# A change to a kernel

A Trainium2 kernel in raw Bass. Each change is traced through the code before it is run; then its result is given, and at the end why.

## The inputs

From the reference program:

~~~python
kernel_name = 'mk_sandwich_d1_jaxref_r4_0ae248'
_drawn_inputs = setup_inputs
def setup_inputs(seed: int=0):
    np.random.seed(seed)
    _w = jnp.asarray
    def _L0_attn_setup():
        import jax, jax.numpy as jnp
        import numpy as np
        B, S, D = (4, 512, 256)
        H, K = (16, 64)
        EPS = 0.001
        key = jax.random.key(seed)
        ks = jax.random.split(key, 11)
        s = 0.02
        return {'x': jax.random.normal(ks[0], (B, S, D), jnp.float32), 'Wq': jax.random.normal(ks[1], (D, H, K), jnp.float32) * s, 'bq': jnp.zeros((H, K), jnp.float32), 'Wk': jax.random.normal(ks[2], (D, H, K), jnp.float32) * s, 'bk': jnp.zeros((H, K), jnp.float32), 'Wv': jax.random.normal(ks[3], (D, H, K), jnp.float32) * s, 'bv': jnp.zeros((H, K), jnp.float32), 'Wo': jax.random.normal(ks[4], (H, K, D), jnp.float32) * s, 'bo': jnp.zeros((D,), jnp.float32), 'gamma': jnp.ones((D,), jnp.float32), 'beta': jnp.zeros((D,), jnp.float32)}
    _L0_attn_in = _L0_attn_setup()
    def _L0_ffn_setup():
        import jax, jax.numpy as jnp
        import numpy as np
        DIM = 256
        HIDDEN = 768
        SCALE = 1.0 / 127.0
        def _dequant(w_int, dtype):
            return w_int.astype(dtype) * jnp.asarray(SCALE, dtype)
        key = jax.random.key(seed)
        k_x, k_g, k_u, k_d = jax.random.split(key, 4)
        x = jax.random.normal(k_x, (4, 512, DIM), dtype=jnp.float32)
        w_gate = jax.random.randint(k_g, (HIDDEN, DIM), -127, 128, dtype=jnp.int32)
        w_up = jax.random.randint(k_u, (HIDDEN, DIM), -127, 128, dtype=jnp.int32)
        w_down = jax.random.randint(k_d, (DIM, HIDDEN), -127, 128, dtype=jnp.int32)
        return {'x': x, 'w_gate': w_gate, 'w_up': w_up, 'w_down': w_down}
    _L0_ffn_in = _L0_ffn_setup()
    _d = {'L0_attn_x': _L0_attn_in['x'], 'L0_attn_Wq': _L0_attn_in['Wq'], 'L0_attn_bq': _L0_attn_in['bq'], 'L0_attn_Wk': _L0_attn_in['Wk'], 'L0_attn_bk': _L0_attn_in['bk'], 'L0_attn_Wv': _L0_attn_in['Wv'], 'L0_attn_bv': _L0_attn_in['bv'], 'L0_attn_Wo': _L0_attn_in['Wo'], 'L0_attn_bo': _L0_attn_in['bo'], 'L0_attn_gamma': _L0_attn_in['gamma'], 'L0_attn_beta': _L0_attn_in['beta'], 'L0_ffn_w_gate': _L0_ffn_in['w_gate'], 'L0_ffn_w_up': _L0_ffn_in['w_up'], 'L0_ffn_w_down': _L0_ffn_in['w_down']}
    _x0 = _d['L0_attn_x']
    _d['L0_attn_x'] = jax.random.normal(jax.random.fold_in(jax.random.key(seed), 1), (2, 2048, 256), dtype=_x0.dtype)
    del _x0
    return _d
def setup_inputs(seed=0):
    import zlib
    import numpy as np
    out = dict(_drawn_inputs(seed))
    spreads = {'L0_attn_bq': (0.0, 0.8),
     'L0_attn_bk': (0.0, 2.0),
     'L0_attn_bv': (0.0, 0.349),
     'L0_attn_bo': (0.0, 0.1),
     'L0_attn_gamma': (1.0, 0.2),
     'L0_attn_beta': (0.0, 0.1)}
    factors = {'L0_attn_Wq': 8.0, 'L0_attn_Wk': 8.0, 'L0_attn_Wv': 8.0}
    for name, (base, spread) in spreads.items():
        noise = np.random.default_rng([zlib.crc32(name.encode()), seed]).standard_normal(out[name].shape)
        drawn = base * np.exp(spread * noise) if base else spread * noise
        out[name] = jnp.asarray(drawn.astype(out[name].dtype))
    for name, factor in factors.items():
        out[name] = (out[name] * factor).astype(out[name].dtype)
    return out
~~~

## The kernel

This version passes the check below. Parts that the changes do not touch are left out, as marked.

~~~python
from contextlib import ExitStack
import concourse.bass as bass
from concourse import mybir
P = 128
ALU = mybir.AluOpType
ACT = mybir.ActivationFunctionType
F32 = mybir.dt.float32
F32R = mybir.dt.float32r
F16 = mybir.dt.float16
I32 = mybir.dt.int32
AX_X = mybir.AxisListType.X
EPS_LN = 1e-5
EPS_ATTN = 1e-3
BLK = 512
RING = 4
PROBS = 8
AHEAD = 6
LO_AHEAD = 3
P_SHIFT = 5.545177444479562
LO_SCALE = 2048.0
CHUNKS_AT = (3, 11)
def lo_on_dve(t):
    return t % 8 in (0, 2, 5)
# ... lines 24 to 34 stand in the diff
        ins.then_inc(step, 1)
        dve.wait_ge(step, value + n[0])
    for t in range(tiles):
        ins = nc.vector.bn_stats(stats[:, t], src[:, t])
    then(ins)
    nc.vector.memset(v[:, :], 0.0)
    for t in range(tiles):
        ins = nc.vector.bn_aggr(mv[:, t], stats[:, t])
    then(ins)
    then(nc.vector.tensor_scalar(v[:, :], mv[:, :, 1], eps, None, ALU.add))
    then(nc.vector.tensor_scalar(w[:, :].bitcast(I32), v[:, :].bitcast(I32), 1, None, ALU.logical_shift_right))
    then(nc.vector.tensor_scalar(y[:, :].bitcast(I32), w[:, :].bitcast(I32), -1.0, RSQRT_SEED, ALU.mult, ALU.add))
    for _ in range(3):
        then(nc.vector.tensor_tensor(w[:, :], y[:, :], y[:, :], ALU.mult))
        then(nc.vector.scalar_tensor_tensor(out=w[:, :], in0=w[:, :], scalar=-0.5, in1=v[:, :],
# ... lines 50 to 60 stand in the diff
    DT = D // P
    KT = S // P
    NB = S // BLK
    TB = BLK // P
    STEPS = NB * KT
    AUX = NB + STEPS
    PRO_AUX = 2 * NB + 2 * KT
    PRO = NB * DT + KT * 2
    VW = 2 * K + 1
    DVE_LO, POOL_LO = lo_counts(STEPS - 1)
    HH = H // 2
    with ExitStack() as ctx:
        sb = lambda n, s, d: ctx.enter_context(nc.sbuf_tensor(n, s, d))
        sem = lambda n: ctx.enter_context(nc.semaphore(n))
        ps_score = ctx.enter_context(nc.psum_tensor("ps_score", [P, RING, BLK], F32))
        ps_aux = ctx.enter_context(nc.psum_tensor("ps_aux", [P, 2, BLK], F32))
        ps_ctx = ctx.enter_context(nc.psum_tensor("ps_ctx", [P, 2, BLK], F32))
        qA = [sb(f"q_hilo{u}", [P, S], F32R) for u in range(2)]
        kA = [sb(f"k_hihi{u}", [P, S], F32R) for u in range(2)]
        qB = [sb(f"q_hi_max{u}", [K + 1, S], F32R) for u in range(2)]
        kB = [sb(f"k_lo_one{u}", [K + 1, S], F32R) for u in range(2)]
# ... lines 82 to 95 left out
        ident = sb("ident", [P, P], F32)
# ... lines 97 to 104 left out
        mv = sb("mv", [P, TB, 2], F32)
        small = (stats, mv, *(sb(f"norm{k}", [P, TB], F32) for k in range(3)))
# ... lines 107 to 166 left out
        def walk(eng, prologue, head):
            with eng.Fori(0, B) as b:
                prologue(b)
                with eng.Fori(0, HH - 1) as i:
                    g = eng.snap(b * H + i * 2)
                    n = 0
                    for u in range(2):
                        n = head(b, i * 2, g, u, False, n)
                g = eng.snap(b * H + (H - 2))
                n = 0
                for u in range(2):
                    n = head(b, H - 2, g, u, True, n)
        block = ctx.enter_context(nc.Block())
        @block.sync
        def _(sp):
            sp.sem_inc(slot_full, 16)
            for u in range(2):
                sp.sem_inc(max_row[u], 16)
                sp.sem_inc(ctx_out[u], 16)
                sp.sem_inc(v_kept[u], 16)
            sp.dma_start(ident[:, :], ident_in).then_inc(const_in, 16)
            sp.dma_start(bias[:, :], bqk).then_inc(const_in, 16)
            def load_w(hd, g):
                sp.wait_ge(w_split, g + 1)
                sp.dma_start(w_raw[:, :, :], wqk_src[bass.ds(hd, 1)]).then_inc(w_in, 16)
            def fill(u, g):
                sp.wait_ge(staged, (g + 1) * NB + 1)
                for dst, src in ((qA[u][0:K], hi_st[0:K]), (qA[u][K:P], lo_st[0:K]),
                                 (kA[u][0:K], hi_st[K:P]), (kA[u][K:P], hi_st[K:P]),
                                 (qB[u][0:K], hi_st[0:K]), (kB[u][0:K], lo_st[K:P])):
                    sp.dma_start(dst.bitcast(F32), src).then_inc(slot_full, 16)
            def load_v(b, hd, u):
                sp.dma_start(V[u][:, :, :], v_scratch[bass.ds(b, 1), bass.ds(hd, 1)]).then_inc(v_full[u], 16)
            def max_row_in(u, blk, n):
                sp.wait_ge(negm_ready, n + 1)
                dst = qB[u][K:K + 1, blk * BLK:(blk + 1) * BLK].rearrange("o (p t) -> o p t", t=TB)
                sp.dma_start(dst.bitcast(F32), negm[:, blk % 2, :].bitcast(F32)).then_inc(max_row[blk % 2], 16)
            def prologue(b):
# ... lines 205 to 214 left out
                sp.dma_start(bv_all, bv.rearrange("(o n) -> o n", o=1).to_broadcast([P, H * K])).then_inc(bv_in, 16)
                for k in range(KT * 2):
                    sp.wait_ge(v_ready, b * KT * 2 + k + 1)
                    sp.dma_start(v_dst[bass.ds(b, 1), k % 2, k // 2], v_new[:, k % 2]).then_inc(v_kept[k % 2], 16)
# ... lines 219 to 239 left out
            for u in range(2):
                sp.wait_ge(ctx_out[u], (B * H * NB // 2 + 1) * 16)
        @block.gpsimd
        def _(pool):
# ... lines 244 to 246 left out
            def head(b, i, g, u, last, n):
                for t in range(STEPS):
# ... lines 249 to 252 left out
                    nc.gpsimd.tensor_tensor(p_l[:, r], p_f[:, r], p_h[:, r], ALU.subtract).then_inc(lo_pool, 1)
# ... lines 254 to 256 left out
        def _(act):
            act.sem_inc(exp_done, RING)
            def prologue(b):
# ... lines 260 to 265 left out
                nc.scalar.activation(wvh_v, wv_raw, ACT.Copy).then_inc(wvh_ready, 1)
                for k in range(KT * 2):
# ... lines 268 to 270 left out
                    nc.scalar.activation(v_new[:, k % 2, :, 0:K], vf, ACT.Copy).then_inc(vh_ready, 1)
                    act.wait_ge(vd_ready, b * KT * 2 + k + 1)
                    nc.scalar.activation(v_new[:, k % 2, :, K + 1:VW], vf, ACT.Copy, scale=LO_SCALE).then_inc(v_ready, 1)
            def head(b, i, g, u, last, n):
                for t in range(STEPS):
                    r, bank = t % PROBS, t % RING
# ... lines 277 to 279 left out
                    nc.scalar.activation(p_h[:, r], ps_score[:, bank], ACT.Exp, scale=K ** -0.5).then_inc(exp_done, 1)
# ... lines 281 to 283 left out
        def _(dve):
            dve.sem_inc(pro_free, RING)
            dve.sem_inc(max_read, 2)
            dve.sem_inc(ctx_free, 1)
            dve.sem_inc(w_split, 1)
            dve.sem_inc(staged, 1)
            nc.vector.memset(v_new[:, :, :, K:K + 1], 1.0)
            dve.wait_ge(const_in, 32)
            def split_w(hd, g):
# ... lines 293 to 297 left out
                nc.vector.tensor_tensor(w_l[:, :, :], w_raw[:, :, :], w_h[:, :, :].bitcast(F32),
                                        ALU.subtract).then_inc(w_split, 1)
            def stage(g, chunk, n, bank):
# ... lines 301 to 306 left out
                nc.vector.tensor_scalar(hi_w[:, cols], ps_aux[:, bank], b_col, None, ALU.add).then_inc(hi_ready, 1)
# ... lines 308 to 311 left out
            def maximum(hd, blk, kt, n, m, bank):
                tt, ch = divmod(kt, NB)
                dve.wait_ge(aux_full, n + 1)
                nc.vector.reduce_max(mx[:, blk % 2, tt, ch:ch + 1], ps_aux[:, bank], AX_X).then_inc(max_read, 1)
                if kt == KT - 1:
# ... lines 317 to 320 left out
                    nc.vector.tensor_scalar(negm[:, blk % 2], mrow[:, blk % 2], -1.0, P_SHIFT * K ** 0.5,
                                            ALU.mult, ALU.add).then_inc(negm_ready, 1)
            def low(hd, t):
                if lo_on_dve(t):
                    r = t % PROBS
                    dve.wait_ge(exp_done, hd * STEPS + t + 1 + RING)
                    nc.vector.tensor_tensor(p_l[:, r], p_f[:, r], p_h[:, r], ALU.subtract).then_inc(lo_dve, 1)
            def evacuate(j, hd):
# ... lines 329 to 332 left out
                nc.vector.tensor_scalar(four(b_sum[:, :, :]), acc[:, :, :, K + 1:VW], 1.0 / LO_SCALE, None,
                                        ALU.mult).then_inc(ev_step, 1)
# ... lines 335 to 337 left out
                nc.vector.tensor_tensor(four(ctx_u[:, :, :]), acc[:, :, :, 0:K], four(b_sum[:, :, :]),
                                        ALU.add).then_inc(ctx_free, 1)
                dve.wait_ge(ctx_free, nb + 2)
                dve.wait_ge(ctx_out[j % 2], (hd * (NB // 2) + j // 2) * 16 + 16)
                nc.vector.tensor_tensor(ctx_n[:, j % 2], ctx_u[:, :, :],
                                        rden[:, :].unsqueeze(2).to_broadcast([P, TB, K]), ALU.mult)\
                    .then_inc(ctx_ready, 1)
            def prologue(b):
                g0 = dve.snap(b * H)
                a0 = dve.snap(g0 * AUX)
                dve.wait_ge(x_in, b * 64 + 64)
# ... lines 349 to 354 stand in the diff
                    cols = slice(gr * BLK, (gr + 1) * BLK)
                    nc.vector.tensor_tensor(xTl[:, c, cols], ps_score[:, k % RING], xTh[:, c, cols].bitcast(F32),
                                            ALU.subtract).then_inc(pro_free, 1)
                split_w(0, g0)
                for c in range(NB):
                    stage(g0, c, a0 + c, c % 2)
                dve.wait_ge(wvh_ready, b + 1)
                nc.vector.tensor_tensor(wvl_v, wv_raw, wvh_v.bitcast(F32), ALU.subtract).then_inc(wv_ready, 1)
                split_w(1, g0 + 1)
                dve.wait_ge(bv_in, b * 16 + 16)
                for k in range(KT * 2):
                    half = k % 2
# ... lines 367 to 370 left out
                    nc.vector.tensor_tensor(vf, ps_score[:, k % RING], bv_all[:, half * BLK:(half + 1) * BLK],
                                            ALU.add).then_inc(pro_free, 1)
                    dve.wait_ge(vh_ready, b * KT * 2 + k + 1)
                    vf3 = vf.rearrange("p (h k) -> p h k", k=K)
                    nc.vector.tensor_tensor(vf3, vf3, v_new[:, k % 2, :, 0:K],
                                            ALU.subtract).then_inc(vd_ready, 1)
# ... lines 377 to 409 left out
        def _(pe):
            pe.sem_inc(pv_done, PROBS)
# ... lines 412 to 416 left out
            def project(g, chunk, bank):
# ... lines 418 to 422 left out
                parts = [(w, t, c) for c in range(DT) for w, t in ((w_h, xTh), (w_l, xTh), (w_h, xTl))]
                for m, (w, t, c) in enumerate(parts):
                    mm = nc.tensor.matmul(ps_aux[:, bank], w[:, c], t[:, c, cols],
                                          start=(m == 0), stop=(m == len(parts) - 1))
                mm.then_inc(aux_full, 1)
# ... lines 428 to 445 left out
            def weigh(u, g, t):
# ... lines 447 to 457 left out
                for q in range(TB):
# ... lines 459 to 462 left out
                    mm = nc.tensor.matmul(acc[:, 0:K + 1], p_l[:, r, q * P:(q + 1) * P], vt[:, 0:K + 1],
                                          start=False, stop=(kt == KT - 1 and q % 2 == 1),
                                          skip_group_check=True)
                mm.then_inc(pv_done, 1)
            def prologue(b):
# ... lines 468 to 470 left out
                for k in range(NB * DT):
                    gr, c = divmod(k, DT)
                    pe.wait_ge(ln_step, (b * NB + gr + 1) * NORM)
                    pe.wait_ge(pro_free, b * PRO + k + 1)
                    xg = x_half[gr // 2][:, gr % 2]
                    for t in range(TB):
                        mm = nc.tensor.transpose(ps_score[:, k % RING, t * P:(t + 1) * P],
                                                 xg[:, t, c * P:(c + 1) * P], ident[:, :])
                    mm.then_inc(pro_full, 1)
# ... lines 480 to 483 left out
                for k in range(KT * 2):
                    tt, half = divmod(k, 2)
                    pe.wait_ge(pro_free, b * PRO + NB * DT + k + 1)
                    toks, cols = slice(tt * P, (tt + 1) * P), slice(half * BLK, (half + 1) * BLK)
                    parts = [(t, w, c) for c in range(DT)
                             for t, w in ((xTh, wvh_v), (xTh, wvl_v), (xTl, wvh_v))]
                    for m, (t, w, c) in enumerate(parts):
                        mm = nc.tensor.matmul(ps_score[:, k % RING], t[:, c, toks], w[:, c, cols],
                                              start=(m == 0), stop=(m == len(parts) - 1))
                    mm.then_inc(pro_full, 1)
# ... lines 494 to 501 left out
            def head(b, i, g, u, last, n):
# ... lines 503 to 505 left out
                for t in range(STEPS):
# ... lines 507 to 510 left out
                        else:
                            project(g + u + 2, a, n % 2)
                        n += 1
                    if t + AHEAD < STEPS:
                        score(u, g + u, t + AHEAD)
                    elif not (last and u == 1):
                        score(1 - u, g + u + 1, t + AHEAD - STEPS)
                    for k in {0: (), 1: (t - 1, t)}.get(kt, (t,)):
# ... lines 519 to 585 stand in the diff
        u_full = sem("u_full")
        h_ready = sem("h_ready")
        h_hi = sem("h_hi")
        h_lo = sem("h_lo")
        o_full = sem("o_full")
        o_read = sem("o_read")
        end_step = sem("end_step")
        res_ready = sem("res_ready")
        stored = [sem(f"stored{u}") for u in range(2)]
# ... lines 595 to 816 stand in the diff
    import concourse.bacc as bacc
    from concourse.bass_utils import run_bass_kernel_spmd
    a = lambda v: np.ascontiguousarray(v)
    D, H, K = L0_attn_Wq.shape
    arrays = {
        "x": a(L0_attn_x),
        "wqk": a(np.concatenate([L0_attn_Wq, L0_attn_Wk], axis=2)),
        "bqk": a(np.concatenate([L0_attn_bq, L0_attn_bk], axis=1).T),
        "Wv": a(np.reshape(L0_attn_Wv, (D, H * K))),
        "bv": a(np.reshape(L0_attn_bv, (H * K,))),
        "Wo": a(np.reshape(L0_attn_Wo, (H * K, D))),
        "bo": a(np.reshape(L0_attn_bo, (D // P, P)).T),
        "gamma": a(L0_attn_gamma),
        "beta": a(L0_attn_beta),
        "wgT": a(np.transpose(L0_ffn_w_gate)),
        "wuT": a(np.transpose(L0_ffn_w_up)),
        "wdT": a(np.transpose(L0_ffn_w_down)),
        "ident": np.eye(P, dtype=np.float32),
    }
    nc = bacc.Bacc("TRN2", target_bir_lowering=False, num_devices=1)
    args = [nc.dram_tensor(f"in_{n}", v.shape, mybir.dt.from_np(v.dtype), kind="ExternalInput").ap()
# ... lines 838 to 842 left out
~~~

## The check

Each version is built for the chip and then run in the instruction-level simulator with its race detector on. The run must end, and the outputs must be finite and agree with the reference within bounds. A version can fail by a data race, a semaphore race, a deadlock, NaN or inf, wrong values, a read of memory that it has not written, or a refusal by the build. The simulator fills memory that was never written with NaN and refuses most reads of bytes that still belong to an earlier tile. The race detector takes semaphore waits and drains, with what follows from them, as order. Queue order serves between TensorE's matmuls and transposes, except in the row-tile case below; on another engine it does not order a compute instruction's write after an earlier compute instruction's read, whatever the distance. It also counts as data races, when nothing orders them, two engines on one PSUM bank and 32-partition quadrant, reads included; two matmuls from different row tiles of one tiling mode into one bank and quadrant; and two Pool instructions in which different Q7 cores both read or both write the same 16 partitions, the cores being counted from each operand's start partition. A wait on an engine's compute instruction covers its earlier compute instructions. Most reads of SBUF or PSUM bytes last written under another tensor's name are refused, padding included.

## Change 1, to the kernel above

~~~diff
--- before.py
+++ after.py
@@ -24,11 +24,12 @@
 def lo_counts(t):
     dve = sum(lo_on_dve(k) for k in range(t + 1))
     return dve, t + 1 - dve
-NORM = 15
+ROOT = 14
+NORM = ROOT + 1
 RSQRT_SEED = float(0x5F3759DF)
-def norm(nc, dve, dst, src, eps, small, step, value):
+def root(nc, dve, src, eps, small, step, value):
     stats, mv, v, y, w = small
-    tiles = dst.shape[1]
+    tiles = src.shape[1]
     n = [0]
     def then(ins):
         n[0] += 1
@@ -50,11 +51,15 @@
                                             op0=ALU.mult, op1=ALU.mult))
         then(nc.vector.scalar_tensor_tensor(out=y[:, :], in0=w[:, :], scalar=1.5, in1=y[:, :],
                                             op0=ALU.add, op1=ALU.mult))
-    for t in range(tiles):
+    assert n[0] == ROOT
+def norm(nc, dve, dst, src, eps, small, step, value):
+    root(nc, dve, src, eps, small, step, value)
+    _, mv, _, y, _ = small
+    for t in range(dst.shape[1]):
         ins = nc.vector.tensor_scalar(dst[:, t], src[:, t], mv[:, t, 0:1], y[:, t:t + 1], ALU.subtract, ALU.mult)
-    then(ins)
-    assert n[0] == NORM
-def attention(nc, x, wqk, bqk, Wv, bv, ident_in, v_scratch, scratch):
+    ins.then_inc(step, 1)
+    dve.wait_ge(step, value + NORM)
+def attention(nc, x, wqk, bqk, Wv, bv, ident_in, v_scratch, scratch, x_mean, x_root):
     B, S, D = x.shape
     H = wqk.shape[1]
     K = wqk.shape[2] // 2
@@ -349,6 +354,8 @@
                 for k in range(NB):
                     xg = x_half[k // 2][:, k % 2]
                     norm(nc, dve, xg, xg, EPS_LN, small, ln_step, (b * NB + k) * NORM)
+                    nc.vector.tensor_copy(x_mean[:, bass.ds(b * NB + k, 1)], mv[:, :, 0].unsqueeze(1))
+                    nc.vector.tensor_copy(x_root[:, bass.ds(b * NB + k, 1)], small[3][:, :].unsqueeze(1))
                 for k in range(NB * DT):
                     gr, c = divmod(k, DT)
                     dve.wait_ge(xh_ready, b * NB * DT + k + 1)
@@ -519,67 +526,74 @@
                         weigh(u, g, k)
                 return n
             walk(pe, prologue, head)
-def feed_forward(nc, x, scratch, Wo, bo, gamma, beta, wgT, wuT, wdT, ident_in, out):
+def feed_forward(nc, x, scratch, Wo, bo, gamma, beta, wgT, wuT, wdT, ident_in, out, x_mean, x_root):
     B, S, D = x.shape
     HK = Wo.shape[0]
     F = wgT.shape[1]
     DT, CT, FT = D // P, HK // P, F // P
     TB = BLK // P
     G = B * S // BLK
-    NA = CT + 2
-    ND = DT + 2
-    NS = 4 * NORM + 2
-    assert DT == 2 and G % 2 == 0
+    FEED = CT + DT
+    TURN = FEED + 2 * DT
+    CHAIN = 3 * ROOT + 4
+    assert DT == 2 and TB == 4 and CT % 2 == 0 and FT % 2 == 0 and G % 2 == 0 and G >= 4
+    def turn_base(g):
+        if isinstance(g, int) and g == G - 1:
+            return 2 * FEED + (G - 2) * TURN + 2 * DT
+        return g * TURN + 2 * FEED
+    def feed_at(f):
+        return range(f * CT // FT, (f + 1) * CT // FT)
     with ExitStack() as ctx:
         sb = lambda n, s, d: ctx.enter_context(nc.sbuf_tensor(n, s, d))
         sem = lambda n: ctx.enter_context(nc.semaphore(n))
         bank = lambda n, k: ctx.enter_context(nc.psum_tensor(n, [P, k, BLK], F32))
-        ps_a = bank("ps_a", 2)
+        ps_t = bank("ps_t", 2)
         ps_y = bank("ps_y", 2)
-        ps_d = bank("ps_d", 2)
-        ps_gu = bank("ps_gu", 2)
+        ps_g = bank("ps_g", 2)
+        ps_u = bank("ps_u", 2)
         id2 = sb("id2", [P, P], F32)
         bo_c = sb("bo_c", [P, DT], F32)
         gam = sb("gam", [P, D], F32)
         bet = sb("bet", [P, D], F32)
-        raw = sb("raw", [P, DT * F], F32)
-        raw_i = sb("raw_i", [P, DT * F], I32)
+        raw = sb("raw", [P, DT * F], I32)
         wo = [sb(f"wo{m}", [P, CT, D], F32R) for m in "hl"]
         wg = [sb(f"wg{m}", [P, DT, F], F32R) for m in "hl"]
         wu = [sb(f"wu{m}", [P, DT, F], F32R) for m in "hl"]
         wd = [sb(f"wd{m}", [P, FT, D], F32R) for m in "hl"]
         c_in = sb("c_in", [P, TB, HK], F32)
-        x_t = sb("x_t", [P, TB, D], F32)
+        x_t = [sb(f"x_t{u}", [P, TB, D], F32) for u in range(2)]
         cT = [sb(f"cT{m}", [P, CT, BLK], F32R) for m in "hl"]
         yT = sb("yT", [P, DT, BLK], F32)
         xn = sb("xn", [P, TB, D], F32)
         z = sb("z", [P, TB, D], F32)
-        x1 = [sb(f"x1_{u}", [P, TB, D], F32) for u in range(2)]
+        late = sb("late", [P, 5, TB * D], F32)
+        tokens = lambda n: late[:, n].rearrange("p (t d) -> p t d", t=TB)
+        halves = lambda n: late[:, n].rearrange("p (c n) -> p c n", c=DT)
+        sg, hf, oT = halves(0), halves(1), halves(2)
+        o_tok = tokens(3)
+        x1 = [sb("x1_0", [P, TB, D], F32), tokens(4)]
         xn2 = sb("xn2", [P, TB, D], F32)
-        oT = sb("oT", [P, DT, BLK], F32)
         nT = [sb(f"nT{m}", [P, DT, BLK], F32R) for m in "hl"]
-        sg = sb("sg", [P, BLK], F32)
-        hf = sb("hf", [P, 2, BLK], F32)
         hT = [sb(f"hT{m}", [P, FT, BLK], F32R) for m in "hl"]
         st2 = sb("st2", [P, TB, 6], F32)
         mv2 = sb("mv2", [P, TB, 2], F32)
         small = (st2, mv2, *(sb(f"norm2_{k}", [P, TB], F32) for k in range(3)))
-        s_const = sem("s_const")
-        raw_in = sem("raw_in")
-        raw_f = sem("raw_f")
-        raw_hi = sem("raw_hi")
-        raw_done = sem("raw_done")
+        const_loaded = sem("const_loaded")
+        w_loaded = [sem(f"w_loaded{k}") for k in range(4)]
+        w_float = sem("w_float")
+        w_hi = sem("w_hi")
+        w_parts = sem("w_parts")
         c_loaded = sem("c_loaded")
-        x_loaded = sem("x_loaded")
-        a_full = sem("a_full")
-        a_free = sem("a_free")
+        x_loaded = [sem(f"x_loaded{u}") for u in range(2)]
+        x_used = sem("x_used")
+        centred = sem("centred")
+        xn_ready = sem("xn_ready")
+        t_full = sem("t_full")
+        t_free = sem("t_free")
         c_hi = sem("c_hi")
         y_full = sem("y_full")
         y_read = sem("y_read")
-        norm_step = sem("norm_step")
-        x_used = sem("x_used")
-        d_full = sem("d_full")
-        d_free = sem("d_free")
+        chain_step = sem("chain_step")
         n_hi = sem("n_hi")
         g_full = sem("g_full")
         silu_done = sem("silu_done")
@@ -595,222 +609,337 @@
         xv = x.rearrange("b (g t p) d -> (b g) p t d", p=P, t=TB)
         ov = out.rearrange("b (g t p) d -> (b g) p t d", p=P, t=TB)
         cv = scratch.rearrange("b (g t p) n -> (b g) p t n", p=P, t=TB)
-        weights = [(Wo.rearrange("(c p) n -> p c n", p=P), wo, False),
-                   (wgT.rearrange("(c p) n -> p c n", p=P), wg, True),
-                   (wuT.rearrange("(c p) n -> p c n", p=P), wu, True),
-                   (wdT.rearrange("(c p) n -> p c n", p=P), wd, True)]
-        def pieces():
-            for src, dst, ints in weights:
-                c, n = src.shape[1], src.shape[2]
-                k = max(1, DT * F // n)
-                for a in range(0, c, k):
-                    e = min(c, a + k)
-                    yield src[:, a:e], [d[:, a:e] for d in dst], ints, (e - a, n)
-        def walk(eng, before, after):
-            before(0, 0)
-            with eng.Fori(0, G // 2 - 1) as i:
-                g = eng.snap(i * 2)
-                before(g + 1, 1)
-                after(g, 0)
-                before(g + 2, 0)
-                after(g + 1, 1)
-            before(G - 1, 1)
-            after(G - 2, 0)
-            after(G - 1, 1)
+        flat = late[:, :, :].rearrange("p a n -> p (a n)")
+        cut = lambda a, c, n: flat[:, a:a + c * n].rearrange("p (c n) -> p c n", c=c)
+        stage_o = cut(0, CT, D)
+        stage_g = cut(CT * D, DT, F).bitcast(I32)
+        stage_d = cut(CT * D + DT * F, FT, D).bitcast(I32)
+        stage_u = raw[:, :].rearrange("p (c n) -> p c n", c=DT)
+        assert CT * D + 2 * DT * F <= 5 * TB * D
+        weights = [(Wo.rearrange("(c p) n -> p c n", p=P), stage_o, wo),
+                   (wgT.rearrange("(c p) n -> p c n", p=P), stage_g, wg),
+                   (wuT.rearrange("(c p) n -> p c n", p=P), stage_u, wu),
+                   (wdT.rearrange("(c p) n -> p c n", p=P), stage_d, wd)]
+        def walk(eng, feed, chain, turn, end):
+            feed(0, 0)
+            feed(1, 1)
+            chain(0, 0)
+            turn(0, 0, True, True, True)
+            with eng.Fori(0, (G - 4) // 2) as i:
+                g = eng.snap(i * 2 + 1)
+                turn(g, 1, False, True, True)
+                turn(g + 1, 0, False, True, True)
+            turn(G - 3, 1, False, True, True)
+            turn(G - 2, 0, False, False, True)
+            turn(G - 1, 1, False, False, False)
+            end(G - 1, 1)
+        nothing = lambda g, u: None
         block = ctx.enter_context(nc.Block())
         @block.sync
         def _(sp):
             row = lambda v: v.rearrange("(o n) -> o n", o=1).to_broadcast([P, D])
+            def load_c(g, transposed):
+                if transposed is not None:
+                    sp.wait_ge(t_full, transposed)
+                sp.dma_start(c_in[:, :, :], cv[bass.ds(g, 1)]).then_inc(c_loaded, 16)
+            def load_x(g, u):
+                sp.wait_ge(x_used, g + 1)
+                sp.dma_start(x_t[u][:, :, :], xv[bass.ds(g, 1)]).then_inc(x_loaded[u], 16)
+            def load_w(k):
+                src, stage, _ = weights[k]
+                sp.dma_start(stage, src).then_inc(w_loaded[k], 16)
+            def store(g, u):
+                sp.wait_ge(res_ready, g + 2)
+                sp.dma_start(ov[bass.ds(g, 1)], x1[u][:, :, :]).then_inc(stored[u], 16)
             for u in range(2):
                 sp.sem_inc(stored[u], 16)
-            sp.dma_start(id2[:, :], ident_in).then_inc(s_const, 16)
-            sp.dma_start(bo_c[:, :], bo).then_inc(s_const, 16)
-            sp.dma_start(gam[:, :], row(gamma)).then_inc(s_const, 16)
-            sp.dma_start(bet[:, :], row(beta)).then_inc(s_const, 16)
-            for n, (src, dst, ints, (c, w)) in enumerate(pieces()):
-                if n:
-                    sp.wait_ge(raw_done, n)
-                to = raw_i if ints else raw
-                sp.dma_start(to[:, 0:c * w].rearrange("p (c n) -> p c n", c=c), src).then_inc(raw_in, 16)
-            def before(g, u):
-                sp.wait_ge(a_free, g * NA + 2)
-                sp.dma_start(c_in[:, :, :], cv[bass.ds(g, 1)]).then_inc(c_loaded, 16)
-                sp.wait_ge(x_used, g + 1)
-                sp.dma_start(x_t[:, :, :], xv[bass.ds(g, 1)]).then_inc(x_loaded, 16)
-            def after(g, u):
-                sp.wait_ge(res_ready, g + 1)
-                sp.dma_start(ov[bass.ds(g, 1)], x1[u][:, :, :]).then_inc(stored[u], 16)
-            walk(sp, before, after)
+            sp.dma_start(id2[:, :], ident_in).then_inc(const_loaded, 16)
+            load_c(0, None)
+            load_w(0)
+            sp.dma_start(bo_c[:, :], bo).then_inc(const_loaded, 16)
+            load_x(0, 0)
+            load_x(1, 1)
+            sp.dma_start(gam[:, :], row(gamma)).then_inc(const_loaded, 16)
+            sp.dma_start(bet[:, :], row(beta)).then_inc(const_loaded, 16)
+            load_c(1, CT)
+            for k in range(1, 4):
+                load_w(k)
+            load_c(2, FEED + CT)
+            load_x(2, 0)
+            def turn(g, u, first, feeds, chains):
+                if not first:
+                    store(g - 1, 1 - u)
+                if feeds and not (isinstance(g, int) and g == G - 3):
+                    load_c(g + 3, turn_base(g) + DT + CT)
+                    load_x(g + 3, 1 - u)
+            walk(sp, nothing, nothing, turn, store)
             for u in range(2):
                 sp.wait_ge(stored[u], 16 * (G // 2 + 1))
         @block.scalar
         def _(act):
-            act.sem_inc(o_read, 2 * DT)
-            act.sem_inc(silu_done, 1)
-            act.wait_ge(s_const, 64)
-            def before(g, u):
-                for k in range(CT):
-                    act.wait_ge(a_full, g * NA + k + 1)
-                    nc.scalar.activation(cT[0][:, k], ps_a[:, k % 2], ACT.Copy).then_inc(c_hi, 1)
+            act.sem_inc(o_read, 3 * DT)
+            act.sem_inc(silu_done, 2)
+            def hi_c(g, k, item):
+                act.wait_ge(t_full, item + 1)
+                nc.scalar.activation(cT[0][:, k], ps_t[:, k % 2], ACT.Copy).then_inc(c_hi, 1)
+            def copy_y(g):
                 for c in range(DT):
                     act.wait_ge(y_full, g * DT + c + 1)
                     nc.scalar.activation(yT[:, c], ps_y[:, c], ACT.Identity, bias=bo_c[:, c:c + 1])\
                         .then_inc(y_read, 1)
-            def after(g, u):
+            def prepare(k):
+                _, stage, parts = weights[k]
+                act.wait_ge(w_loaded[k], 16)
+                if k:
+                    nc.scalar.activation(stage.bitcast(F32), stage, ACT.Copy, scale=1.0 / 127.0).then_inc(w_float, 1)
+                    act.wait_ge(w_float, k)
+                nc.scalar.activation(parts[0][:, :, :], stage.bitcast(F32) if k else stage, ACT.Copy).then_inc(w_hi, 1)
+            def feed(g, u):
+                if g == 0:
+                    act.wait_ge(const_loaded, 64)
+                    prepare(0)
+                for k in range(CT):
+                    hi_c(g, k, g * FEED + k)
+                copy_y(g)
+                if g == 0:
+                    for k in range(1, 4):
+                        prepare(k)
+            def turn(g, u, first, feeds, chains):
+                base = turn_base(g)
                 for c in range(DT):
-                    act.wait_ge(d_full, g * ND + c + 1 + ND)
-                    nc.scalar.activation(nT[0][:, c], ps_d[:, c], ACT.Copy).then_inc(n_hi, 1)
+                    act.wait_ge(t_full, base + c + 1)
+                    nc.scalar.activation(nT[0][:, c], ps_t[:, c], ACT.Copy).then_inc(n_hi, 1)
+                def hi_h(f):
+                    act.wait_ge(h_ready, g * FT + f + 3)
+                    nc.scalar.activation(hT[0][:, f], hf[:, f % 2], ACT.Copy).then_inc(h_hi, 1)
                 act.wait_ge(o_full, g * DT + DT)
                 for f in range(FT):
                     act.wait_ge(g_full, g * FT + f + 1)
                     act.wait_ge(h_ready, g * FT + f + 1)
-                    nc.scalar.activation(sg[:, :], ps_gu[:, 0], ACT.Silu).then_inc(silu_done, 1)
-                    act.wait_ge(h_ready, g * FT + f + 2)
-                    nc.scalar.activation(hT[0][:, f], hf[:, f % 2], ACT.Copy).then_inc(h_hi, 1)
+                    nc.scalar.activation(sg[:, f % 2], ps_g[:, f % 2], ACT.Silu).then_inc(silu_done, 1)
+                    if feeds:
+                        for k in feed_at(f):
+                            hi_c(g + 2, k, base + DT + k)
+                    if f:
+                        hi_h(f - 1)
+                hi_h(FT - 1)
+                if feeds:
+                    copy_y(g + 2)
                 for c in range(DT):
                     act.wait_ge(o_full, g * DT + c + 1 + DT)
                     nc.scalar.activation(oT[:, c], ps_y[:, c], ACT.Copy).then_inc(o_read, 1)
-            walk(act, before, after)
+            walk(act, feed, nothing, turn, nothing)
         @block.gpsimd
         def _(pool):
             pool.sem_inc(h_lo, 2)
-            def after(g, u):
+            pool.sem_inc(res_ready, 1)
+            def norm_x(g, u):
+                if not (isinstance(g, int) and g == 0):
+                    pool.wait_ge(chain_step, (g - 1) * CHAIN + 1)
+                pool.wait_ge(x_loaded[u], (g - u) * 8 + 16)
+                stat = lambda v: v[:, bass.ds(g, 1)].rearrange("p o t -> p (o t)").unsqueeze(2)\
+                    .to_broadcast([P, TB, D])
+                nc.gpsimd.tensor_tensor(xn[:, :, :], x_t[u][:, :, :], stat(x_mean), ALU.subtract)\
+                    .then_inc(centred, 1)
+                pool.wait_ge(centred, g + 1)
+                nc.gpsimd.tensor_tensor(xn[:, :, :], xn[:, :, :], stat(x_root), ALU.mult).then_inc(xn_ready, 1)
+            def residual(g, u):
+                pool.wait_ge(end_step, (g + 1) * NORM)
+                nc.gpsimd.tensor_tensor(x1[u][:, :, :], x1[u][:, :, :], o_tok[:, :, :], ALU.add)\
+                    .then_inc(res_ready, 1)
+            def turn(g, u, first, feeds, chains):
                 for f in range(FT):
                     pool.wait_ge(h_hi, g * FT + f + 1)
                     nc.gpsimd.tensor_tensor(hT[1][:, f], hf[:, f % 2], hT[0][:, f].bitcast(F32),
                                             ALU.subtract).then_inc(h_lo, 1)
-            walk(pool, lambda g, u: None, after)
+                    if f == 1 and not first:
+                        residual(g - 1, 1 - u)
+                if feeds:
+                    norm_x(g + 2, u)
+            walk(pool, norm_x, nothing, turn, residual)
         @block.vector
         def _(dve):
-            dve.sem_inc(a_free, 2)
-            dve.sem_inc(d_free, 2)
-            dve.sem_inc(h_ready, 1)
-            dve.sem_inc(x_used, 1)
-            dve.wait_ge(s_const, 64)
-            quantised = 0
-            for n, (src, dst, ints, (c, w)) in enumerate(pieces()):
-                dve.wait_ge(raw_in, 16 * (n + 1))
-                flat = raw[:, 0:c * w].rearrange("p (c n) -> p c n", c=c)
-                if ints:
-                    if n:
-                        dve.wait_ge(raw_done, n)
-                    ri = raw_i[:, 0:c * w].rearrange("p (c n) -> p c n", c=c)
-                    nc.vector.tensor_scalar(flat, ri, 1.0 / 127.0, None, ALU.mult).then_inc(raw_f, 1)
-                    quantised += 1
-                    dve.wait_ge(raw_f, quantised)
-                nc.vector.tensor_copy(dst[0], flat).then_inc(raw_hi, 1)
-                dve.wait_ge(raw_hi, n + 1)
-                nc.vector.tensor_tensor(dst[1], flat, dst[0].bitcast(F32), ALU.subtract).then_inc(raw_done, 1)
-            def before(g, u):
-                s0 = g * NS
+            dve.sem_inc(t_free, 2)
+            dve.sem_inc(h_ready, 2)
+            dve.sem_inc(x_used, 2)
+            dve.wait_ge(const_loaded, 64)
+            def prepare(k):
+                _, stage, parts = weights[k]
+                dve.wait_ge(w_hi, k + 1)
+                nc.vector.tensor_tensor(parts[1][:, :, :], stage.bitcast(F32) if k else stage, parts[0][:, :, :].bitcast(F32),
+                                        ALU.subtract).then_inc(w_parts, 1)
+            def lo_c(g, k):
+                dve.wait_ge(c_hi, g * CT + k + 1)
+                nc.vector.tensor_tensor(cT[1][:, k], ps_t[:, k % 2], cT[0][:, k].bitcast(F32),
+                                        ALU.subtract).then_inc(t_free, 1)
+            def add_x(g, item):
+                dve.wait_ge(xn_ready, g + 1)
+                for c in range(2):
+                    dve.wait_ge(t_full, item + c + 1)
+                    half = slice(2 * c, 2 * c + 2)
+                    nc.vector.tensor_tensor(z[:, half], ps_t[:, c].rearrange("p (t d) -> p t d", d=D), xn[:, half],
+                                            ALU.add).then_inc(t_free, 1)
+                dve.wait_ge(t_free, item + 2 + 2)
+            _, mv, _, y, _ = small
+            col = lambda t: (mv[:, t, 0:1], y[:, t:t + 1])
+            def root_z(g, u):
+                root(nc, dve, z, EPS_ATTN, small, chain_step, g * CHAIN)
+            def gamma_beta(g, u):
+                for t in range(TB):
+                    ins = nc.vector.scalar_tensor_tensor(out=z[:, t], in0=z[:, t], scalar=col(t)[0], in1=gam[:, :],
+                                                         op0=ALU.subtract, op1=ALU.mult)
+                ins.then_inc(chain_step, 1)
+                dve.wait_ge(chain_step, g * CHAIN + ROOT + 1)
+                for t in range(TB):
+                    ins = nc.vector.scalar_tensor_tensor(out=z[:, t], in0=z[:, t], scalar=col(t)[1], in1=bet[:, :],
+                                                         op0=ALU.mult, op1=ALU.add)
+                ins.then_inc(chain_step, 1)
+                dve.wait_ge(chain_step, g * CHAIN + ROOT + 2)
+            def root_again(g, u):
+                root(nc, dve, z, EPS_LN, small, chain_step, g * CHAIN + ROOT + 2)
+            def first_residual(g, u):
+                for t in range(TB):
+                    ins = nc.vector.tensor_scalar(z[:, t], z[:, t], *col(t), ALU.subtract, ALU.mult)
+                ins.then_inc(chain_step, 1)
+                dve.wait_ge(chain_step, g * CHAIN + 2 * ROOT + 3)
+                dve.wait_ge(stored[u], (g - u) * 8 + 16)
+                nc.vector.tensor_tensor(x1[u][:, :, :], x_t[u][:, :, :], z[:, :, :], ALU.add).then_inc(x_used, 1)
+                dve.wait_ge(x_used, g + 3)
+            def norm_x1(g, u):
+                norm(nc, dve, xn2, x1[u], EPS_LN, small, chain_step, g * CHAIN + 2 * ROOT + 3)
+            def last_norm(g, u):
+                norm(nc, dve, o_tok, o_tok, EPS_LN, small, end_step, g * NORM)
+            def feed(g, u):
+                if g == 0:
+                    prepare(0)
                 for k in range(CT):
-                    dve.wait_ge(c_hi, g * CT + k + 1)
-                    nc.vector.tensor_tensor(cT[1][:, k], ps_a[:, k % 2], cT[0][:, k].bitcast(F32),
-                                            ALU.subtract).then_inc(a_free, 1)
-                dve.wait_ge(x_loaded, g * 16 + 16)
-                norm(nc, dve, xn, x_t, EPS_LN, small, norm_step, s0)
-                for c in range(2):
-                    dve.wait_ge(a_full, g * NA + CT + c + 1)
-                    half = slice(2 * c, 2 * c + 2)
-                    nc.vector.tensor_tensor(z[:, half], ps_a[:, c].rearrange("p (t d) -> p t d", d=D), xn[:, half],
-                                            ALU.add).then_inc(a_free, 1)
-                dve.wait_ge(a_free, g * NA + NA + 2)
-                norm(nc, dve, xn, z, EPS_ATTN, small, norm_step, s0 + NORM)
-                wide = lambda v: v[:, :].unsqueeze(1).to_broadcast([P, TB, D])
-                nc.vector.tensor_tensor(xn[:, :, :], xn[:, :, :], wide(gam), ALU.mult).then_inc(norm_step, 1)
-                dve.wait_ge(norm_step, s0 + 2 * NORM + 1)
-                nc.vector.tensor_tensor(xn[:, :, :], xn[:, :, :], wide(bet), ALU.add).then_inc(norm_step, 1)
-                dve.wait_ge(norm_step, s0 + 2 * NORM + 2)
-                norm(nc, dve, z, xn, EPS_LN, small, norm_step, s0 + 2 * NORM + 2)
-                dve.wait_ge(stored[u], (g - u) * 8 + 16)
-                nc.vector.tensor_tensor(x1[u][:, :, :], x_t[:, :, :], z[:, :, :], ALU.add).then_inc(x_used, 1)
-                dve.wait_ge(x_used, g + 2)
-                dve.wait_ge(d_full, g * ND + DT)
-                norm(nc, dve, xn2, x1[u], EPS_LN, small, norm_step, s0 + 3 * NORM + 2)
-            def after(g, u):
+                    lo_c(g, k)
+                if g == 0:
+                    add_x(0, CT)
+                    for k in range(1, 4):
+                        prepare(k)
+            def chain(g, u):
+                for piece in (root_z, gamma_beta, root_again, first_residual, norm_x1):
+                    piece(g, u)
+                add_x(1, FEED + CT)
+            def turn(g, u, first, feeds, chains):
+                base = turn_base(g)
                 for c in range(DT):
                     dve.wait_ge(n_hi, g * DT + c + 1)
-                    nc.vector.tensor_tensor(nT[1][:, c], ps_d[:, c], nT[0][:, c].bitcast(F32),
-                                            ALU.subtract).then_inc(d_free, 1)
+                    nc.vector.tensor_tensor(nT[1][:, c], ps_t[:, c], nT[0][:, c].bitcast(F32),
+                                            ALU.subtract).then_inc(t_free, 1)
                 for f in range(FT):
                     dve.wait_ge(u_full, g * FT + f + 1)
-                    dve.wait_ge(silu_done, g * FT + f + 2)
+                    dve.wait_ge(silu_done, g * FT + f + 3)
                     dve.wait_ge(h_lo, g * FT + f + 1)
-                    nc.vector.tensor_tensor(hf[:, f % 2], ps_gu[:, 1], sg[:, :], ALU.mult).then_inc(h_ready, 1)
+                    nc.vector.tensor_tensor(hf[:, f % 2], ps_u[:, f % 2], sg[:, f % 2], ALU.mult)\
+                        .then_inc(h_ready, 1)
+                    if feeds:
+                        for k in feed_at(f):
+                            lo_c(g + 2, k)
+                    if f == 0 and not first:
+                        last_norm(g - 1, 1 - u)
+                    if f == 1 and chains:
+                        root_z(g + 1, 1 - u)
+                    if f == 2 and chains:
+                        gamma_beta(g + 1, 1 - u)
+                    if f == 3 and chains:
+                        root_again(g + 1, 1 - u)
+                if chains:
+                    first_residual(g + 1, 1 - u)
+                    norm_x1(g + 1, 1 - u)
+                if feeds:
+                    add_x(g + 2, base + DT + CT)
+                item = base + DT + (FEED if feeds else 0)
+                dve.wait_ge(res_ready, g + 1)
                 for c in range(2):
-                    dve.wait_ge(d_full, g * ND + DT + c + 1 + ND)
-                    nc.vector.tensor_copy(z[:, 2 * c:2 * c + 2], ps_d[:, c].rearrange("p (t d) -> p t d", d=D))\
-                        .then_inc(d_free, 1)
-                dve.wait_ge(d_free, g * ND + ND + 2)
-                norm(nc, dve, z, z, EPS_LN, small, end_step, g * NORM)
-                nc.vector.tensor_tensor(x1[u][:, :, :], x1[u][:, :, :], z[:, :, :], ALU.add).then_inc(res_ready, 1)
-            walk(dve, before, after)
+                    dve.wait_ge(t_full, item + c + 1)
+                    nc.vector.tensor_copy(o_tok[:, 2 * c:2 * c + 2],
+                                          ps_t[:, c].rearrange("p (t d) -> p t d", d=D)).then_inc(t_free, 1)
+                dve.wait_ge(t_free, item + DT + 2)
+            walk(dve, feed, chain, turn, last_norm)
         @block.tensor
         def _(pe):
-            pe.sem_inc(d_full, ND)
             pe.sem_inc(o_full, DT)
-            pe.wait_ge(s_const, 64)
-            pe.wait_ge(raw_done, len(list(pieces())))
+            pe.wait_ge(const_loaded, 64)
             def product(dst, terms):
                 passes = [(w[m], t[k]) for w, t in terms for m, k in ((0, 0), (1, 0), (0, 1))]
                 for n, (w, t) in enumerate(passes):
                     mm = nc.tensor.matmul(dst, w, t, start=(n == 0), stop=(n == len(passes) - 1))
                 return mm
-            def turn_back(dst, src, c):
-                for t in range(2):
-                    for w in range(DT):
-                        mm = nc.tensor.transpose(dst[:, (t * DT + w) * P:(t * DT + w + 1) * P],
-                                                 src[:, w, (2 * c + t) * P:(2 * c + t + 1) * P], id2[:, :])
-                return mm
-            def before(g, u):
+            def turn_back(src, item):
+                for c in range(2):
+                    pe.wait_ge(t_free, item + c + 1)
+                    for t in range(2):
+                        for w in range(DT):
+                            mm = nc.tensor.transpose(ps_t[:, c, (t * DT + w) * P:(t * DT + w + 1) * P],
+                                                     src[:, w, (2 * c + t) * P:(2 * c + t + 1) * P], id2[:, :])
+                    mm.then_inc(t_full, 1)
+            def turn_tile(bank_of, src, item):
+                pe.wait_ge(t_free, item + 1)
+                for t in range(TB):
+                    mm = nc.tensor.transpose(ps_t[:, bank_of, t * P:(t + 1) * P], src(t), id2[:, :])
+                mm.then_inc(t_full, 1)
+            def turn_c(k, item):
+                turn_tile(k % 2, lambda t: c_in[:, t, k * P:(k + 1) * P], item)
+            def project_out(g, item):
+                pe.wait_ge(t_free, item + 1 + 2)
+                for c in range(DT):
+                    pe.wait_ge(o_read, g * DT + c + 1)
+                    product(ps_y[:, c], [([w[:, k, c * P:(c + 1) * P] for w in wo], [t[:, k] for t in cT])
+                                         for k in range(CT)]).then_inc(y_full, 1)
+            def feed(g, u):
                 pe.wait_ge(c_loaded, g * 16 + 16)
                 for k in range(CT):
-                    pe.wait_ge(a_free, g * NA + k + 1)
-                    for t in range(TB):
-                        mm = nc.tensor.transpose(ps_a[:, k % 2, t * P:(t + 1) * P],
-                                                 c_in[:, t, k * P:(k + 1) * P], id2[:, :])
-                    mm.then_inc(a_full, 1)
-                pe.wait_ge(a_free, g * NA + CT + 2)
-                pe.wait_ge(o_read, (g + 1) * DT)
+                    turn_c(k, g * FEED + k)
+                if g == 0:
+                    pe.wait_ge(w_parts, 1)
+                project_out(g, g * FEED + CT - 1)
+                pe.wait_ge(y_read, g * DT + DT)
+                turn_back(yT, g * FEED + CT)
+            def turn(g, u, first, feeds, chains):
+                base = turn_base(g)
+                pe.wait_ge(chain_step, (g + 1) * CHAIN)
                 for c in range(DT):
-                    product(ps_y[:, c], [([w[:, k, c * P:(c + 1) * P] for w in wo], [t[:, k] for t in cT])
-                                         for k in range(CT)]).then_inc(y_full, 1)
-                pe.wait_ge(y_read, g * DT + DT)
-                for c in range(2):
-                    pe.wait_ge(a_free, g * NA + CT + c + 1)
-                    turn_back(ps_a[:, c], yT, c).then_inc(a_full, 1)
-            def after(g, u):
-                pe.wait_ge(norm_step, g * NS + NS)
-                for c in range(DT):
-                    pe.wait_ge(d_free, g * ND + c + 1)
-                    for t in range(TB):
-                        mm = nc.tensor.transpose(ps_d[:, c, t * P:(t + 1) * P], xn2[:, t, c * P:(c + 1) * P],
-                                                 id2[:, :])
-                    mm.then_inc(d_full, 1)
-                pe.wait_ge(d_free, g * ND + DT + 2)
+                    turn_tile(c, lambda t: xn2[:, t, c * P:(c + 1) * P], base + c)
+                if first:
+                    pe.wait_ge(w_parts, 4)
+                pe.wait_ge(t_free, base + DT + 2)
+                if feeds:
+                    pe.wait_ge(c_loaded, (g + 2) * 16 + 16)
                 for f in range(FT):
                     fs = slice(f * P, (f + 1) * P)
-                    for m, (w, full, free) in enumerate(((wg, g_full, silu_done), (wu, u_full, h_ready))):
+                    for ps, w, full, free in ((ps_g, wg, g_full, silu_done), (ps_u, wu, u_full, h_ready)):
                         pe.wait_ge(free, g * FT + f + 1)
-                        product(ps_gu[:, m], [([v[:, c, fs] for v in w], [t[:, c] for t in nT])
-                                              for c in range(DT)]).then_inc(full, 1)
+                        product(ps[:, f % 2], [([v[:, c, fs] for v in w], [t[:, c] for t in nT])
+                                               for c in range(DT)]).then_inc(full, 1)
+                    if feeds:
+                        for k in feed_at(f):
+                            turn_c(k, base + DT + k)
+                if feeds:
+                    project_out(g + 2, base + DT + CT - 1)
                 pe.wait_ge(h_lo, g * FT + FT + 2)
-                pe.wait_ge(y_read, G * DT if isinstance(g, int) else (g + 2) * DT)
                 for c in range(DT):
+                    pe.wait_ge(y_read, (g + 2) * DT + c + 1 if feeds else G * DT)
+                    if feeds and c == 1:
+                        turn_back(yT, base + DT + CT)
+                    if not feeds and not chains:
+                        pe.wait_ge(o_read, g * DT + c + 1 + 2 * DT)
                     product(ps_y[:, c], [([w[:, f, c * P:(c + 1) * P] for w in wd], [t[:, f] for t in hT])
                                          for f in range(FT)]).then_inc(o_full, 1)
-                pe.wait_ge(o_read, (g + 3) * DT)
-                for c in range(2):
-                    pe.wait_ge(d_free, g * ND + DT + c + 1)
-                    turn_back(ps_d[:, c], oT, c).then_inc(d_full, 1)
-            walk(pe, before, after)
+                pe.wait_ge(o_read, (g + 4) * DT)
+                turn_back(oT, base + DT + (FEED if feeds else 0))
+            walk(pe, feed, nothing, turn, nothing)
 def program(nc, x, wqk, bqk, Wv, bv, Wo, bo, gamma, beta, wgT, wuT, wdT, ident, out):
     B, S, _ = x.shape
     scratch = nc.dram_tensor("heads", (B, S, Wo.shape[0]), F32, kind="Internal").ap()
     v_scratch = nc.dram_tensor("v_heads", (B, wqk.shape[1], P, S // P, wqk.shape[2] + 1), F16, kind="Internal").ap()
     nc.disable_value_cache = True
-    attention(nc, x, wqk, bqk, Wv, bv, ident, v_scratch, scratch)
-    feed_forward(nc, x, scratch, Wo, bo, gamma, beta, wgT, wuT, wdT, ident, out)
+    groups, tiles = B * S // BLK, BLK // P
+    with nc.sbuf_tensor("x_mean", [P, groups, tiles], F32) as x_mean, \
+            nc.sbuf_tensor("x_root", [P, groups, tiles], F32) as x_root:
+        attention(nc, x, wqk, bqk, Wv, bv, ident, v_scratch, scratch, x_mean, x_root)
+        feed_forward(nc, x, scratch, Wo, bo, gamma, beta, wgT, wuT, wdT, ident, out, x_mean, x_root)
 def kernel(L0_attn_x, L0_attn_Wq, L0_attn_bq, L0_attn_Wk, L0_attn_bk, L0_attn_Wv, L0_attn_bv, L0_attn_Wo,
            L0_attn_bo, L0_attn_gamma, L0_attn_beta, L0_ffn_w_gate, L0_ffn_w_up, L0_ffn_w_down):
     import numpy as np
~~~

### Trace

1. The hunks, in order.
- `norm` is split into `root` (`ROOT` = 14 steps) plus one step.
- The attention prologue gains two copies of `mv` and `y` into `x_mean`, `x_root`.
- Buffers: banks `ps_t`, `ps_y`, `ps_g`, `ps_u`; two `x_t`; `late`, holding `sg`, `hf`, `oT`, `o_tok`, `x1[1]`; new semaphores.
- Weight staging in `late` and `raw`, a new `walk`, all five engine programs rewritten.
- `program` allocates `x_mean`, `x_root`.

2. Numbers: G = 8, DT = 2, CT = 8, FT = 6, FEED = 10, TURN = 14, CHAIN = 46. A chain counts 14 + 2 + 14 + 1 + 15 = 46. `turn_base` is 20, 34, … 104 for g = 6; that turn has 4 items, and `turn_base(7)` = 20 + 84 + 4 = 108. `feed_at` gives {0}, {1}, {2,3}, {4}, {5}, {6,7}.

3. Attention copies. They carry no increment. Can the next `norm` overwrite `mv` or `y` under them? Its first step is `bn_stats`, which writes `stats`, then `then(ins)` waits, and that wait covers the earlier copies. `bn_aggr` and the `y` writes come later. Pool reads `x_mean` after `x_loaded`; SP issues that DMA after its final `ctx_out` waits, at the end of a pipeline whose `ctx_ready` increments follow the copies on DVE. All indices 0..7 are written. The attention load of `x` is left out, so its token order against `(g t p)` is not checked.

4. Space per partition: constants 2568, `raw` 6144, weights 53248, `c_in` 16384, `x_t` 8192, `cT` 32768, `yT`/`xn`/`z` 12288, `late` 20480, `x1_0`/`xn2` 8192, `nT` 8192, `hT` 24576, under 500 of small tensors: about 189 KiB. The Trainium skill, "SBUF — State Buffer", gives about 208 KiB usable. PSUM uses 8 banks.

5. Staging in `late` (5120 words). `stage_o` is 0..2048 (`sg`, `hf`), `stage_g` 2048..3584, `stage_d` 3584..5120, all under one name. Can a later user overwrite a stage early? The first Silu waits `g_full`, which follows `pe.wait_ge(w_parts, 4)`; each `w_parts` follows `w_hi`. `oT` follows `o_full`. `hf`, `o_tok`, `x1[1]` are written on DVE after `u_full`, so after the same wait. The DMAs go int32 to int32 view and float to float, with no cast. The in-place conversion is followed by `act.wait_ge(w_float, k)`, values 1, 2, 3.

6. Start-up. `load_x(0)`, `load_x(1)` need `x_used` 1 and 2, given by DVE before its `const_loaded` wait, so `gam` and `bet` are issued and 64 is reached. `load_c(1, 8)` follows the eight transposes of group 0, then weights 1..3 load. DVE runs `add_x(0)`, `prepare(1..3)`, `lo_c(1, ·)`, the chain of group 0, `add_x(1, 18)`. Pool's `norm_x(1)` needs `chain_step` 1, which arrives before `add_x(1)` asks for `xn_ready` 2. Nothing waits in a circle.

7. Ring `ps_t`. PE fills base, base+1 (`xn2`), base+2..9 (`c_in`), base+10, 11 (`yT`), base+12, 13 (`oT`). DVE frees in the same order. Bases are even, so the bank is the item's parity. With `t_free` starting at 2, `item + 1` means item − 2 is freed. `project_out(2, 29)` waits 32, all of `cT[1]`. For the `xn2` and `c_in` items ACT reads a bank first and DVE only after `c_hi` or `n_hi`. "PSUM — Partial Sum Buffer" of the Trainium skill forbids two engines on one bank and quadrant, reads included; these waits keep them apart.

8. `c_in`. Loads wait `t_full` 8, 18, then base + 10 (30 for g = 0): the transposes of the previous contents are done. One load is in flight on `c_loaded` at a time. Turn 4 loads group 7 and turn 5 skips.

9. `ps_y`. `o_read` starts at 6. `project_out(g + 2)` waits 2g + 5 + c, the copy c of turn g − 1. The down product c waits `y_read` 2g + 5 + c, the `copy_y(g + 2)` read of the same bank. For g = 6, 7 it waits 16, and for g = 7 `o_read` 19, 20, reached after turn 6. `turn_back(yT)` runs at c = 1 with both halves written; `turn_back(oT)` waits 2g + 8. Rewrites of `yT` and `oT` follow later PE increments.

10. Gate loop. With `silu_done`, `h_ready`, `h_lo` starting at 2, PE's waits at f + 1 mean step f − 2 has read the bank. Silu into `sg[:, f % 2]` waits for multiply f − 2; the multiply waits `silu_done` f + 3 and `h_lo` f + 1, which covers ACT's and Pool's reads of `hf`. Is there a cycle at f = 3? PE's k = 4 needs `lo_c(2)`, behind multiply 2, which needs Pool step 0, which needs `hi_h(0)` at ACT's f = 1. All of these point backwards. `hT[0]` is rewritten after `o_full` 2g + 2.

11. Shared `mv2` and `y`. Order in a turn: `last_norm`, `root_z`, `gamma_beta`, `root_again`, `first_residual`, `norm_x1`. Each consumer runs before the next `root`, and each piece ends on a wait, as "VectorE: DVE Perf Modes" in the Trainium skill demands for a same-engine read after write. `gamma_beta` forms (z − mean)·gamma·rstd + beta, the same function as before up to rounding.

12. `xn`, `z`, `x_t`. `norm_x(2)` waits `chain_step` 47, the first step of `root_z(1)`, issued after `add_x(1)` read `xn`. `add_x` rewrites `z` after `dve.wait_ge(x_used, g + 3)` and ends on `t_free` item + 4. `load_x(2, 0)` waits `x_used` 3, the residual of group 0, which also follows Pool's read through `xn_ready`. `x_loaded[0]` is awaited at 16, 32, 48, 64. Pool's operands are all SBUF from partition 0, and `centred` separates its two instructions.

13. `x1`, `o_tok`. `residual(g)` waits `end_step` 15(g + 1). `store(g)` waits `res_ready` g + 2, from a start of 1. `first_residual(2)` waits `stored[0]` 32, the store of group 0, which SP issues in turn 1 before `load_x(4)`. The `o_tok` copy waits `res_ready` g + 1. The end runs `last_norm(7)`, `residual(7)` at 120, `store(7)`, and each `stored` reaches 80.

14. Weighing. No count disagrees, no cycle appears and every reuse traced has its wait. The riskiest new access is Pool's rewrite of `xn`, closed by `pool.wait_ge(chain_step, (g - 1) * CHAIN + 1)`; next is the reuse of the stages in `late`, closed by `pe.wait_ge(w_parts, 4)`. The token order of step 3 stays unchecked. The version is expected to pass.

Verdict before the run: it passes the check (chance of passing: 80 in 100).

### Result

The version passed the check.

## Why change 1 passed

A near version deadlocked:

~~~text
DeadlockException: Deadlock detected!
simulate(): machine quiescent with 47 timeline(s) still parked — deadlock:
  core 0 I-29512: parked on SemWait { wait: SyncWait { sync_type: semaphore, id: 157, ant_name: Some("y_full"), wait_mode: sem_ge_imm, wait_value: Some(5), wait_reg: None }, receive_overhead_ns: 8 }
  core 0 I-30353: parked on SemWait { wait: SyncWait { sync_type: semaphore, id: 165, ant_name: Some("h_hi"), wait_mode: sem_ge_reg, wait_value: None, wait_reg: Some("Pool_tmp_30350") }, receive_overhead_ns: 35 }
[cut]
~~~

From that version to this one:

~~~diff
--- before.py
+++ after.py
@@ -678,5 +678,5 @@
         @block.scalar
         def _(act):
-            act.sem_inc(o_read, 2 * DT)
+            act.sem_inc(o_read, 3 * DT)
             act.sem_inc(silu_done, 2)
             def hi_c(g, k, item):
@@ -925,8 +925,8 @@
                         turn_back(yT, base + DT + CT)
                     if not feeds and not chains:
-                        pe.wait_ge(o_read, g * DT + c + 1 + DT)
+                        pe.wait_ge(o_read, g * DT + c + 1 + 2 * DT)
                     product(ps_y[:, c], [([w[:, f, c * P:(c + 1) * P] for w in wd], [t[:, f] for t in hT])
                                          for f in range(FT)]).then_inc(o_full, 1)
-                pe.wait_ge(o_read, (g + 3) * DT)
+                pe.wait_ge(o_read, (g + 4) * DT)
                 turn_back(oT, base + DT + (FEED if feeds else 0))
             walk(pe, feed, nothing, turn, nothing)
~~~

The tightest place is the handover of the `ps_y` banks, shared by `project_out` and the down product, from the down product's `oT` copies to `project_out`, counted on `o_read`. `project_out(g, item)` waits `pe.wait_ge(o_read, g * DT + c + 1)`. In turn 0 it runs for group 2 and needs 5 and 6, before any `oT` copy exists, because those copies wait `o_full`, which PE raises later in the same turn. Three groups are projected before the first copy, so the start must be `3 * DT` = 6, and `act.sem_inc(o_read, 3 * DT)` supplies it. From turn 1 on, 2g + 5 + c is exactly copy c of turn g − 1.

The near version starts at `2 * DT` = 4. Groups 0 and 1 pass on 1..4; PE stops at 5. ACT stops in `copy_y(g + 2)` on `y_full` 2·2 + 0 + 1 = 5, the message's first line, and `o_read` rises only after that point. Pool, parked on `h_hi`, has likely finished turn 0 and needs 7, which ACT gives in turn 1. PE's line is cut from the message; its wait follows from the code.

The rule comes from the code: a wait must be reachable by increments not queued behind it. The other two waits moved by `DT` with the start; at their old values they would pass one turn's copies early (not run).

On a chip. No chip run of this version is shown, and a pass in the simulator leaves that open.

The trace in hindsight. Step 9 decided it: start 6, waits 2g + 5 + c, 19 and 20 for g = 7, 2g + 8 before `turn_back(oT)`.

Step 4: "about 189 KiB" holds; with `weights` at its 53248 the sum is about 193.5 thousand bytes, 189 KiB, and the weight pairs recount to 16384 + 3·12288 = 53248, so the figure stands. 

Step 9 did not spell out turn 0, where the starting count alone meets 5 and 6. Step 3 rested partly on left-out lines, the attention load of `x` and the chain to `ctx_out`; the agreement with the reference settles the token order.

To carry over. When a software pipeline is deepened so that more producers run before the first consumer, recount the semaphore's starting credit against the first turn's waits by hand. Shift by the same amount every wait on that semaphore other than the one that lacked the credit.
